# A change to a kernel

A Trainium2 kernel in raw Bass. Each change is traced through the code before it is run; then its result is given, and at the end why.

## The inputs

The reference program's inputs, by name, type and shape:

~~~text
L0_attn_hidden_states: float32 [1, 1024, 256]
L0_attn_Wq: float32 [256, 1024]
L0_attn_Wk: float32 [256, 1024]
L0_attn_Wv: float32 [256, 2048]
L0_attn_Wg: float32 [256, 2048]
L0_attn_Ws: float32 [256, 1024]
L0_attn_Wo: float32 [2048, 256]
L0_attn_g_norm_weight: float32 [128]
L0_ffn_gate_w: float32 [64, 256]
L0_ffn_w13: float32 [64, 256, 256]
L0_ffn_w2: float32 [64, 256, 128]
L1_attn_w_qkv: float32 [768, 256]
L1_attn_w_swiglu: float32 [2048, 256]
L1_attn_w_out: float32 [256, 1024]
L1_ffn_gate_w: float32 [256, 32]
L1_ffn_wg: float32 [32, 256, 96]
L1_ffn_wu: float32 [32, 256, 96]
L1_ffn_wd: float32 [32, 96, 256]
L1_ffn_sg: float32 [256, 192]
L1_ffn_su: float32 [256, 192]
L1_ffn_sd: float32 [192, 256]
~~~

## The kernel

This version passes the check below. Parts that the changes do not touch are left out, as marked.

~~~python
from contextlib import ExitStack
import concourse.bass as bass
from concourse import mybir
F32, F32R, I32 = mybir.dt.float32, mybir.dt.float32r, mybir.dt.int32
ALU = mybir.AluOpType
ACT = mybir.ActivationFunctionType
AX = mybir.AxisListType.X
P = 128
T, D = 1024, 256
TT = T // P
KD = D // P
NP = 8
HALF = T // 2
EPS_LN, EPS_O, EPS_RMS = 1e-5, 1e-5, 1.1920929e-07
E0, TOP0, F0 = 64, 8, 128
E1, TOP1, F1, SH = 32, 6, 96, 2
ESW = 8
WROW = 4 * P + D
CAP, HC = 192, 96
JUNK = E0 * CAP
LISTED = JUNK + T * TOP0
STEPS = 16
EXPERT_PAIRS = E0 // STEPS
EP = E0 + 4
IDX = 2 * (E0 + 6)
RING = 4
USES = [("tr", 8, "A"), ("v", 4, "A"), ("s", 2, "D"), ("k", 2, "A"), ("q", 2, "D"), ("pvT", 2, "D"),
        ("oT", 4, "D"), ("wo", 4, "D"), ("g", 4, "D")]
LAST_USES = [("tr", 8, "A"), ("v", 4, "A"), ("pvT", 2, "D"), ("oT", 4, "D"), ("wo", 4, "D"), ("g", 4, "D"),
             ("oT_end", 4, "D"), ("wo_end", 4, "D")]
def laid_out(uses):
    first, taken_by = {}, []
    for name, n, who in uses:
        first[name] = len(taken_by)
        taken_by += [who] * n
    return first, taken_by
FIRST_USE, TAKEN_BY = laid_out(USES)
LAST_FIRST, LAST_TAKEN_BY = laid_out(LAST_USES)
NG, NGD, NGA = len(TAKEN_BY), TAKEN_BY.count("D"), TAKEN_BY.count("A")
PRO, PRO_D, PRO_A = 6, 4, 2
PASSES = ((1, 0), (0, 1), (0, 0))
class Pair:
    def __init__(self, j, off, experts=False, combine=False):
        self.j, self.off, self.experts, self.combine = j, off, experts, combine
        self.first = isinstance(j, int) and off == 0
        self.last = isinstance(j, int) and off == NP - 1
    def at(self, per, k):
        v = self.off * per + k
        return v if isinstance(self.j, int) else self.j * per + v
    def use(self, name, i=0):
        return (LAST_FIRST if self.last else FIRST_USE)[name] + i
    def full(self, n):
        return self.at(NG, PRO + n + 1)
    def taken(self, n):
        taken_by = LAST_TAKEN_BY if self.last else TAKEN_BY
        who = taken_by[n]
        k = taken_by[:n + 1].count(who)
        return (who, self.at(NGD, PRO_D + k)) if who == "D" else (who, self.at(NGA, PRO_A + k))
def need(eng, sem, value):
    if isinstance(value, int) and value <= 0:
        return
    eng.wait_ge(sem, value)
class Dense:
    def __init__(self, sem, name):
        self.w = [sem(f"{name}_w0"), sem(f"{name}_w1")]
        self.gu, self.sil, self.h, self.y, self.acc, self.hi, self.lo, self.made = (
            sem(f"{name}_{n}") for n in ("gu", "sil", "h", "y", "acc", "hi", "lo", "made"))
def build(nc, x, wqks, wvg, wo, gnw, gate0, w0, wqkv, wsw, gate1, w1, out):
    listed = nc.dram_tensor("listed", (LISTED, 1), I32, kind="Internal").ap()
    xn_rows = nc.dram_tensor("xn_rows", (T, D), F32, kind="Internal").ap()
    y_rows = nc.dram_tensor("y_rows", (JUNK + 1, D), F32, kind="Internal").ap()
    ctx = ExitStack()
    with ctx:
        def sb(name, *shape, dt=F32, stack=ctx):
            return stack.enter_context(nc.sbuf_tensor(name, [P, *shape], dt))
        def sem(name):
            return ctx.enter_context(nc.semaphore(name))
        bank = [ctx.enter_context(nc.psum_tensor(f"bank{i}", [P, 512], F32)) for i in range(8)]
        G = bank[0:2]
        SC, OUT, ST = bank[2], bank[3], bank[4]
        XT, GU, YB = bank[5], bank[6], bank[7]
# ... lines 82 to 90 left out
        acc = sb("acc", TT, D)
        xT_hi, xT_lo = (sb(f"xT_{part}", KD, T, dt=F32R) for part in ("hi", "lo"))
        stats = sb("stats", TT, 6)
        mv = sb("mv", TT, 2)
        veps = sb("veps", TT)
        rstd = sb("rstd", TT)
        gate0_sb = sb("gate0_sb", KD, E0)
        gate1_sb = sb("gate1_sb", KD, E1)
        comb0 = sb("comb0", TT, E0)
        over0 = sb("over0", TT, E0)
        prob = sb("prob", TT, E0)
        left = sb("left", TT, E0)
        chosen = sb("chosen", TT, E0)
        fits = sb("fits", TT, E0)
        top = sb("top", TT, 8)
        w8 = sb("w8", TT, 8)
        slot_i = sb("slot_i", TT, 8, dt=I32)
        row_i = sb("row_i", TT, 8, dt=I32)
        rmax = sb("rmax", TT)
        rsum = sb("rsum", TT)
        over_p = sb("over_p", 1)
        over_i = sb("over_i", 1, dt=I32)
        list_i = sb("list_i", HC, dt=I32)
        list_f = sb("list_f", HC)
        idx = sb("idx", IDX, dt=I32)
        stage = sb("stage", 32, dt=I32)
        wqks_sb = sb("wqks_sb", 3, KD, P)
        wvg_sb = sb("wvg_sb", KD, 2, D)
        wqks_hi, wqks_lo = (sb(f"wqks_{part}", 3, KD, P, dt=F32R) for part in ("hi", "lo"))
        wvg_hi, wvg_lo = (sb(f"wvg_{part}", KD, 2, D, dt=F32R) for part in ("hi", "lo"))
        wo_raw = sb("wo_raw", 2, D)
        wo_sb = sb("wo_sb", 2, D)
        gnw_sb = sb("gnw_sb", 1)
        kT = sb("kT", T)
        qbd = sb("qbd", TT, 2, P)
        pbd = sb("pbd", TT, 2, P)
        ker = sb("ker", TT, 3, P)
        th = sb("th", 2, HALF)
        masked = sb("masked", 2, 2 * P)
        sk_sb = sb("sk_sb", P)
        sv_sb = sb("sv_sb", D)
        mx = sb("mx", 16)
        sm = sb("sm", 16)
        rs = sb("rs", 16)
        ss = sb("ss", 16)
        pw = sb("pw", 16)
        sc16 = sb("sc16", 16)
        o_n = sb("o_n", TT, D)
        room = sb("room", RING * (WROW + 2 * D))
        wex = room[:, 0:RING * WROW].rearrange("p (r n) -> p r n", r=RING)
        xg = room[:, RING * WROW:RING * (WROW + 2 * D)].rearrange("p (r h d) -> p r h d", r=RING, h=2)
        xgT = sb("xgT", 2, KD, CAP)
        sil_s = sb("sil_s", 2, CAP)
        hT_s = sb("hT_s", 2, CAP)
        yg = room[:, 0:2 * TOP0 * D].rearrange("p (a b d) -> p a b d", a=2, b=TOP0)
        first_use = ExitStack()
        eT = sb("eT", T, stack=first_use)
        eTb = sb("eTb", T, stack=first_use)
        zT = sb("zT", T, stack=first_use)
        rT = sb("rT", T, stack=first_use)
        v_sb = sb("v_sb", TT, D, stack=first_use)
        o_sb = sb("o_sb", TT, D, stack=first_use)
        y_sb = sb("y_sb", 2, 2, D, stack=first_use)
        ok = sb("ok", TT, P, stack=first_use)
        goT = sb("goT", 4, T, stack=first_use)
        gT, oT = goT[:, 0:2, :], goT[:, 2:4, :]
        first_use.close()
        w_hi, w_lo = ([sb(f"w_{part}{b}", T, dt=F32R)[:] for b in range(2)] for part in ("hi", "lo"))
        h_hi, h_lo = (sb(f"h_{part}", 2, HALF, dt=F32R)[:] for part in ("hi", "lo"))
        y_hi, y_lo = (sb(f"y_{part}", KD, T, dt=F32R)[:] for part in ("hi", "lo"))
        pv = ok
        comb1 = chosen[:, :, 0:E1 + SH]
        sil = th
        th_rows = th[:].rearrange("p a t -> p (a t)").rearrange("p (c t) -> p c t", c=TT)
        xn, sclip = o_n, zT
        xnT = v_sb[:].rearrange("p c d -> p (c d)").rearrange("p (k t) -> p k t", k=KD)
        qkv_qk = goT.rearrange("p a t -> p (a t)").rearrange("p (c n) -> p c n", c=TT)
        qkv_v = xg.rearrange("p a b d -> p (a b) d")
        junk_q = o_sb[:]
        junk_k = ker[:].rearrange("p c a t -> p (c a t)")[:, 0:TT * D].rearrange("p (c d) -> p c d", c=TT)
        wqkv_sb = wex[:, 2:4, :].rearrange("p a n -> p (a n)")
        wqkv_v = wqkv_sb.rearrange("p (k n) -> p k n", k=KD)
        thq, thT, wcT = v_sb, gT, oT
        h_f32 = kT[:].rearrange("p (a t) -> p a t", a=2)
        wk, wv = o_sb, o_n
        kvT = qbd[:].rearrange("p (k c) h t -> p k (c h t)", k=KD)
        wcum = pbd[:].rearrange("p (k c) h t -> p k (c h t)", k=KD)
        kvcum = ker[:].rearrange("p c a t -> p (c a t)")[:, 0:KD * T].rearrange("p (k t) -> p k t", k=KD)
        yT = kvcum
        names = """s_x s_c s_pool s_dve s_var s_rstd s_xn s_xT s_xTe s_lg s_sh s_ex s_comb s_gw s_wqks s_wvg s_wo s_wos
            s_gfull s_gD s_gA s_e s_eb s_rT s_sc s_mask s_out s_okD s_oA s_st s_stc s_sub s_pv s_th s_ms s_pw s_on
            s_att s_chosen s_rank s_slot s_xnd s_zero s_scat s_listed s_listf s_lT s_idx s_flag s_flagi
            s_T s_Te s_gus s_sl s_hs s_ys s_ye s_cadd s_w8
            s_qkv s_qkve s_qms s_qpw s_thw s_wvv s_t3 s_t3e s_rqk s_done s_gates s_tick s_wh s_wl s_xh s_xl s_half s_yc""".split()
        (s_x, s_c, s_pool, s_dve, s_var, s_rstd, s_xn, s_xT, s_xTe, s_lg, s_sh, s_ex, s_comb, s_gw, s_wqks, s_wvg, s_wo,
         s_wos, s_gfull, s_gD, s_gA, s_e, s_eb, s_rT, s_sc, s_mask, s_out, s_okD, s_oA, s_st, s_stc, s_sub, s_pv, s_th,
         s_ms, s_pw, s_on, s_att, s_chosen, s_rank, s_slot, s_xnd, s_zero, s_scat, s_listed, s_listf, s_lT, s_idx,
         s_flag, s_flagi, s_T, s_Te, s_gus, s_sl, s_hs, s_ys, s_ye, s_cadd, s_w8,
         s_qkv, s_qkve, s_qms, s_qpw, s_thw, s_wvv, s_t3, s_t3e, s_rqk, s_done, s_gates, s_tick, s_wh, s_wl, s_xh, s_xl, s_half, s_yc) = map(sem, names)
        s_we = [sem(f"s_we{i}") for i in range(RING)]
        s_xg = [sem(f"s_xg{i}") for i in range(RING)]
        s_yst = [sem(f"s_yst{i}") for i in range(2)]
        s_yg = [sem(f"s_yg{i}") for i in range(4)]
        fall, dense = Dense(sem, "fall"), Dense(sem, "dense")
        block = ctx.enter_context(nc.Block())
        def score_bank(pair, m):
            return SC if pair.experts or m % 2 == 0 else XT
        def pair_bodies(eng, body):
            with eng.Fori(0, EXPERT_PAIRS) as j:
                body(Pair(j, 1, experts=True))
            with eng.Fori(0, 2) as j:
                body(Pair(j, 1 + EXPERT_PAIRS, combine=True))
            body(Pair(0, NP - 1))
        @block.sync
        def _(sp):
            sp.dma_start(acc[:], x.rearrange("(c p) d -> p c d", p=P)).then_inc(s_x, 16)
            sp.dma_start(wqks_sb[:], wqks[0]).then_inc(s_wqks, 16)
            sp.dma_start(gate0_sb[:], gate0).then_inc(dense.w[0], 16)
            sp.dma_start(gnw_sb[:], gnw).then_inc(s_gw, 16)
            sp.dma_start(gate1_sb[:], gate1).then_inc(dense.w[1], 16)
            sp.wait_ge(s_c, 9)
            sp.dma_start(listed[0:JUNK, :].rearrange("(a b) o -> a (b o)", a=P), zero_i[:]).then_inc(s_zero, 16)
            sp.dma_start(y_rows[JUNK:JUNK + 1, :], pbd[0:1, 0, :, :].rearrange("p a b -> p (a b)")).then_inc(s_zero, 16)
            sp.wait_ge(s_xn, TT)
            sp.dma_start(xn_rows.rearrange("(c p) d -> p c d", p=P), xn[:]).then_inc(s_xnd, 16)
            for e in range(RING):
                sp.dma_start(wex[:, e, :], w0[e]).then_inc(s_we[e], 16)
            def body(pair):
                if not pair.last:
                    sp.wait_ge(s_wl, pair.at(2, 1))
                    sp.wait_ge(s_wqks, pair.at(16, 16))
                    sp.dma_start(wqks_sb[:], wqks[pair.j + (pair.off + 1)]).then_inc(s_wqks, 16)
                if not pair.first:
                    if pair.last:
                        sp.wait_ge(s_wl, pair.at(2, 0))
                    sp.wait_ge(s_wvg, pair.at(16, 0))
                sp.dma_start(wvg_sb[:], wvg[pair.j + pair.off]).then_inc(s_wvg, 16)
                if not pair.first:
                    sp.wait_ge(s_wos, pair.at(1, 0))
                    sp.wait_ge(s_wo, pair.at(16, 0))
                sp.dma_start(wo_raw[:], wo[pair.j + pair.off]).then_inc(s_wo, 16)
                if pair.experts:
                    j = pair.j
                    for s in range(STEPS):
                        sp.wait_ge(s_ye, j * STEPS + (s + 2))
                        rows = y_rows[bass.ds(j * (STEPS * CAP) + s * CAP, CAP), :]
                        sp.dma_start(rows.rearrange("(h p) d -> p h d", h=2), y_sb[0:HC, s % 2, :, :]).then_inc(s_yst[s % 2], 16)
                        sp.wait_ge(s_we[s % RING], j * 64 + (s // RING + 1) * 16)
                        sp.dma_start(wex[:, s % RING, :], w0[j * STEPS + (s + RING)]).then_inc(s_we[s % RING], 16)
            body(Pair(0, 0))
            sp.wait_ge(s_scat, 16 * TT * TOP0)
            sp.dma_start(list_i[:], listed[0:P * HC, :].rearrange("(r p) o -> r (p o)", p=HC)).then_inc(s_listed, 16)
            pair_bodies(sp, body)
            def dense_loads(dn, w, u0, ne, f):
                with sp.Fori(0, ne // 2) as j:
                    for b in range(2):
                        sp.wait_ge(dn.lo, j * 2 + (u0 // 2 + b + 1))
                        sp.wait_ge(dn.w[b], j * 16 + (u0 // 4 + 1) * 16)
                        sp.dma_start(wex[:, b, 0:4 * f + D], w[j * 2 + b]).then_inc(dn.w[b], 16)
            for e in range(RING):
                sp.wait_ge(s_we[e], 16 * (EP // RING))
            for i in range(4):
                sp.wait_ge(s_yg[i], 16 * TOP0 * TT // 4)
            sp.wait_ge(s_cadd, 1 + TT * TOP0)
            sp.wait_ge(s_flagi, 1)
            over = sp.value_load(over_i[0:1, 0:1], min_val=0, max_val=1)
            with sp.If(over > 0):
                for b in range(2):
                    sp.dma_start(wex[:, b, :], w0[b]).then_inc(fall.w[b], 16)
                    sp.wait_ge(fall.w[b], 16)
                dense_loads(fall, w0, 0, E0, F0)
                sp.wait_ge(fall.acc, 2 + 2 * E0)
            sp.dma_start(wqkv_sb, wqkv.rearrange("p k n -> p (k n)")).then_inc(s_gw, 16)
            dense_loads(dense, w1, 0, E1 + SH, F1)
            dense_loads(dense, wsw, 2 * (E1 + SH), ESW, P)
            sp.wait_ge(dense.acc, 2 + 2 * (E1 + SH + ESW))
            sp.dma_start(out.rearrange("(c p) d -> p c d", p=P), acc[:]).then_inc(s_done, 16)
            sp.wait_ge(s_done, 16)
        @block.gpsimd
        def _(pool):
            g = nc.gpsimd
            g.memset(ident[:], 0.0).then_inc(s_pool, 1)
            g.memset(causal[:], 1.0).then_inc(s_pool, 1)
            g.memset(before_t[:], 1.0).then_inc(s_pool, 1)
# ... lines 275 to 293 left out
            def ln_power(n):
                pool.wait_ge(s_var, n + 1)
                g.tensor_tensor(rstd[:], veps[:], neg_half[:, 0:TT], ALU.pow).then_inc(s_rstd, 1)
            ln_power(0)
            pool.wait_ge(s_gw, 16)
            g.tensor_scalar(gnw_sb[:], gnw_sb[:], 0.5, None, ALU.mult).then_inc(s_gates, 1)
            pool.wait_ge(s_gates, 1)
            def split_lo(raw, hi, lo, made):
                pool.wait_ge(s_wh, made)
                g.tensor_tensor(lo[:], raw[:], hi[:], ALU.subtract).then_inc(s_wl, 1)
            def power(pair):
                pool.wait_ge(s_ms, pair.at(1, 0))
                g.tensor_tensor(pw[:], ss[:], neg_half[:], ALU.pow).then_inc(s_pw, 1)
            def keep_e(pair):
                if not pair.first:
                    pool.wait_ge(s_sc, pair.at(16, 0))
                pool.wait_ge(s_e, pair.at(1, 1))
                pool.sem_inc(s_tick, 1)
                g.tensor_copy(eTb[:], eT[:]).then_inc(s_eb, 1)
            def scale_wo(pair):
                pool.wait_ge(s_gfull, pair.full(pair.use("wo", 3)))
                pool.wait_ge(s_wo, pair.at(16, 16))
                g.tensor_tensor(wo_sb[:], wo_raw[:], gnw_sb[:].unsqueeze(2).broadcast_to([P, 2, D]),
                                ALU.mult).then_inc(s_wos, 1)
            def gather_tokens(slot, col):
                for h in range(2):
                    g.indirect_dma_start(xg[0:HC, slot, h, :], None, xn_rows,
                                         bass.IndirectOffsetOnAxis(ap=stage[0:HC, col + h:col + h + 1], axis=0)
                                         ).then_inc(s_xg[slot], 16)
            def body(pair):
# ... lines 324 to 328 left out
                if pair.first:
                    pool.wait_ge(s_zero, 32)
                    pool.wait_ge(s_slot, 1)
                    for c in range(TT):
                        for k in range(TOP0):
                            g.indirect_dma_start(listed, bass.IndirectOffsetOnAxis(ap=slot_i[:, c, k:k + 1], axis=0),
                                                 token_id[:, c:c + 1], None).then_inc(s_scat, 16)
                    scale_wo(pair)
                    return
                if pair.experts:
                    j = pair.j
                    for slot in range(RING):
                        pool.wait_ge(s_xg[slot], j * 128 + (64 if slot == 0 else 32))
                    pool.sem_inc(s_tick, 1)
                    g.tensor_copy(stage[:], idx[:, bass.ds(j * 32 + 2 * (RING + 1), 32)]).then_inc(s_idx, 1)
                    pool.wait_ge(s_idx, j + 3)
                for s in range(STEPS):
                    if pair.experts:
                        slot = (s + 1) % RING
                        pool.wait_ge(s_T, pair.j * STEPS + (s + 2))
                        pool.sem_inc(s_tick, 1)
                        gather_tokens(slot, 2 * s)
                    if s == 3:
# ... lines 352 to 357 left out
            def combine_body(pair):
                j = pair.j
                keep_e(pair)
                pool.wait_ge(s_cadd, j * 32 + 1)
                pool.sem_inc(s_tick, 1)
                g.tensor_copy(stage[:].rearrange("p (a b) -> p a b", b=8), row_i[:, bass.ds(j * 4, 4), :]).then_inc(s_idx, 1)
                pool.wait_ge(s_idx, j + 3 + EXPERT_PAIRS)
                pool.sem_inc(s_tick, 1)
                for q in range(4):
                    for k in range(TOP0):
                        if q >= 2 and k % 4 == 0:
                            pool.wait_ge(s_cadd, j * 32 + (TOP0 * (q - 2) + k + 5))
                            pool.sem_inc(s_tick, 1)
                        g.indirect_dma_start(yg[:, q % 2, k, :], None, y_rows,
                                             bass.IndirectOffsetOnAxis(ap=stage[:, 8 * q + k:8 * q + k + 1], axis=0)
# ... lines 373 to 400 left out
            with pool.Fori(0, 2) as j:
                combine_body(Pair(j, 1 + EXPERT_PAIRS, combine=True))
            body(Pair(0, NP - 1))
            pool.wait_ge(s_ms, NP)
            g.tensor_tensor(pw[:], ss[:], neg_half[:], ALU.pow).then_inc(s_pw, 1)
            def split_weights(dn, u0, ne, f):
                with pool.Fori(0, ne // 2) as j:
                    for b in range(2):
                        pool.wait_ge(dn.hi, j * 2 + (u0 // 2 + b + 1))
                        n = 4 * f + D
                        g.tensor_tensor(w_lo[b][:, 0:n], wex[:, b, 0:n], w_hi[b][:, 0:n], ALU.subtract).then_inc(dn.lo, 1)
# ... lines 412 to 417 left out
            for k in range(KD):
                pool.wait_ge(s_wh, 2 * NP + k + 1)
                g.tensor_tensor(w_lo[k][:, 0:3 * D], wqkv_v[:, k, :], w_hi[k][:, 0:3 * D], ALU.subtract).then_inc(s_wl, 1)
            ln_power(1)
            ln_power(2)
            pool.wait_ge(s_qms, 1)
            g.tensor_tensor(pw[:], ss[:], neg_half[:], ALU.pow).then_inc(s_qpw, 1)
            split_weights(dense, 0, E1 + SH, F1)
            split_weights(dense, 2 * (E1 + SH), ESW, P)
        @block.tensor
        def _(pe):
# ... lines 429 to 433 left out
            def transposed_tokens(n):
                for i in range(4):
                    pe.wait_ge(s_xn, n * TT + 2 * i + 2)
                    for c in range(2):
                        for k in range(KD):
                            o = (c * KD + k) * P
                            last = tr(bank[4 + i][:, o:o + P], xn[:, 2 * i + c, k * P:(k + 1) * P], ident[:])
                    last.then_inc(s_xT, 1)
            def logits(n, gate, ne):
                pe.wait_ge(s_xTe, 4 * n + 4)
                for c in range(TT):
                    for k in range(KD):
                        last = mm(bank[3][:, c * ne:(c + 1) * ne], xnT[:, k, c * P:(c + 1) * P], gate[:, k, :],
                                  start=k == 0, stop=k == KD - 1)
                last.then_inc(s_lg, 1)
                pe.wait_ge(s_xh, 4 * n + 4)
            def g_free(pair, n):
                if n >= 2:
                    who, value = pair.taken(n - 2)
                    pe.wait_ge(s_gD if who == "D" else s_gA, value)
                else:
                    pe.wait_ge(s_gD, pair.at(NGD, PRO_D - 1 + n))
            def split_product(o, terms):
                for i, (lhs, rhs) in enumerate(terms):
                    last = mm(o, lhs, rhs, start=i == 0, stop=i == len(terms) - 1)
                return last
            def project_sqk(i, hf, bk):
                half = slice(hf * HALF, (hf + 1) * HALF)
                last = split_product(bk[:], [((wqks_hi, wqks_lo)[a][:, i, k, :], (xT_hi, xT_lo)[b][:, k, half])
                                             for a, b in PASSES for k in range(KD)])
                last.then_inc(s_gfull, 1)
# ... lines 465 to 467 left out
            logits(0, gate0_sb, E0)
            pe.wait_ge(s_wl, 1)
            pe.wait_ge(s_xl, 4)
            for n in range(PRO):
                if n >= 4:
# ... lines 473 to 485 left out
            def tokens_T(slot, xg_count, par, te):
                pe.wait_ge(s_xg[slot], xg_count)
                if te is not None:
                    pe.wait_ge(s_Te, te)
                for h in range(2):
                    for k in range(KD):
                        o = k * CAP + h * HC
                        last = tr(XT[:, o:o + HC], xg[0:HC, slot, h, k * P:(k + 1) * P], ident[0:HC, 0:HC])
                last.then_inc(s_T, 1)
            def gate_up_s(slot, w_count, par, te, free):
                pe.wait_ge(s_we[slot], w_count)
                pe.wait_ge(s_Te, te)
                if free is not None:
                    pe.wait_ge(s_hs, free)
                for gu in range(2):
                    for k in range(KD):
                        w = (gu * KD + k) * P
                        last = mm(GU[:, gu * CAP:(gu + 1) * CAP], wex[:, slot, w:w + P], xgT[:, par, k, :],
                                  start=k == 0, stop=k == KD - 1)
                last.then_inc(s_gus, 1)
# ... lines 506 to 527 left out
            def body(pair):
# ... lines 529 to 538 left out
                def scores(m, lhs, rhs):
                    before = m if pair.experts else m - 1
                    if not (pair.first and before <= 0):
                        pe.wait_ge(s_mask, pair.at(16, before))
                    if m == 0 and not pair.first and not pair.experts:
                        pe.wait_ge(s_Te, E0 + 2)
                    mm(score_bank(pair, m)[:, 0:2 * P], lhs, rhs, start=True, stop=True).then_inc(s_sc, 1)
                def out_free(m):
                    if m == 0:
                        if not pair.first:
                            pe.wait_ge(s_oA, pair.at(8, 0))
                    elif m <= 8:
                        pe.wait_ge(s_okD, pair.at(8, m))
                    else:
                        pe.wait_ge(s_oA, pair.at(8, m - 8))
                def expert_front(s):
                    tokens_T((s + 2) % RING, j * 128 + ((s + 2) // RING + 1) * 32, s % 2, j * STEPS + (s + 2))
                def expert_back(s):
                    b, par = (s + 1) % RING, s % 2
                    pe.wait_ge(s_hs, j * STEPS + (s + 2))
                    pe.wait_ge(s_ye, j * STEPS + (s + 1))
                    for h in range(2):
                        last = mm(YB[0:HC, h * D:(h + 1) * D], hT_s[:, par, h * HC:(h + 1) * HC],
                                  wex[:, s % RING, 4 * P:4 * P + D], start=True, stop=True)
                    last.then_inc(s_ys, 1)
                    gate_up_s(b, j * 64 + ((s + 1) // RING + 1) * 16, (s + 1) % 2, j * STEPS + (s + 2), j * STEPS + (s + 2))
                def sc_a(c):
                    scores(c, kT[:, c * P:(c + 1) * P], qbd[:, c, :, :])
                sc_a(0)
                for c in range(TT):
# ... lines 569 to 588 left out
                    if pair.experts:
                        expert_back(c)
                pe.wait_ge(s_wl, pair.at(2, 2))
                for i in range(4):
                    n = pair.use("v", i)
# ... lines 594 to 600 left out
                if not pair.last:
                    pe.wait_ge(s_wl, pair.at(2, 3))
                    for i, name in enumerate(("s", "k", "q")):
                        for hf in range(2):
# ... lines 605 to 631 left out
                def sc_b(c):
                    scores(8 + c, eTb[:, c * P:(c + 1) * P], pbd[:, c, :, :])
# ... lines 634 to 680 left out
                def down(j, u, b):
                    pe.wait_ge(dn.h, j * 4 + (u0 + u + 3))
                    pe.wait_ge(dn.acc, j * 4 + (u0 + u + 1))
                    terms = ((h_lo, w_hi[b]), (h_hi, w_lo[b]), (h_hi, w_hi[b]))
                    for c in range(4):
                        yb = bank[4 + (u % 2) * 2 + c // 2]
                        for i, (h, w) in enumerate(terms):
                            last = mm(yb[:, (c % 2) * D:(c % 2 + 1) * D], h[0:f, u % 2, c * P:(c + 1) * P],
                                      w[0:f, 4 * f:4 * f + D], start=i == 0, stop=i == len(terms) - 1)
                    last.then_inc(dn.y, 1)
                gate_up(0, 0, 0, 0)
                def units(j, last):
                    for u in range(4):
                        if u < 3:
                            gate_up(j, u + 1, (u + 1) // 2, (u + 1) % 2)
                        elif not last:
                            gate_up(j, 4, 0, 0)
                        down(j, u, u // 2)
# ... lines 699 to 707 left out
            logits(1, gate1_sb, E1)
            pe.wait_ge(s_wl, 2 * NP + KD)
            pe.wait_ge(s_xl, 8)
            for c in range(TT):
                b0, b1 = (0, 1) if c % 2 == 0 else (2, 7)
                if c >= 2:
                    pe.wait_ge(s_qkve, c - 1)
                for o, cols in ((bank[b0][:], slice(0, 2 * D)), (bank[b1][:, 0:D], slice(2 * D, 3 * D))):
                    last = split_product(o, [((xT_hi, xT_lo)[a][:, k, c * P:(c + 1) * P], (w_hi, w_lo)[b][k][:, cols])
                                             for a, b in PASSES for k in range(KD)])
                last.then_inc(s_qkv, 1)
            for i, (src, made) in enumerate(((thq, s_thw), (wk, s_thw), (wv, s_wvv))):
                if i == 0:
                    pe.wait_ge(s_qkve, TT)
                for q in range(4):
                    pe.wait_ge(made, (2 * q + 2, 2 * q + 10, q + 1)[i])
                    n = 4 * i + q
                    if n >= 4:
                        pe.wait_ge(s_t3e, n - 3)
                    for k in range(KD):
                        for c in range(2):
                            o = (k * 2 + c) * P
                            last = tr(bank[n % 4][:, o:o + P], src[:, 2 * q + c, k * P:(k + 1) * P], ident[:])
                    last.then_inc(s_t3, 1)
            pe.wait_ge(s_t3e, 12)
            pe.wait_ge(s_comb, 1)
            dense_pass(dense, xT_hi, xT_lo, 0, E1 + SH, F1)
            pe.wait_ge(s_yc, 1 + 5 * ((E1 + SH) // 2 - 1))
            dense_pass(dense, y_hi, y_lo, 2 * (E1 + SH), ESW, P)
        @block.scalar
        def _(act):
            A = nc.scalar.activation
            copy = nc.scalar.copy
            def transposed_tokens(n):
                for i in range(4):
                    act.wait_ge(s_xT, 4 * n + i + 1)
                    made = bank[4 + i][:].rearrange("p (c k t) -> p k c t", c=2, k=KD)
                    for dst, done in ((xnT, s_xTe), (xT_hi, s_xh)):
                        copy(dst[:, :, 2 * i * P:(2 * i + 2) * P].rearrange("p k (c t) -> p k c t", c=2),
                             made).then_inc(done, 1)
            act.wait_ge(s_wqks, 16)
            copy(wqks_hi[:], wqks_sb[:]).then_inc(s_wh, 1)
            transposed_tokens(0)
            act.wait_ge(s_sh, 1)
# ... lines 752 to 757 left out
            act.wait_ge(s_wvg, 16)
            copy(wvg_hi[:], wvg_sb[:]).then_inc(s_wh, 1)
            act.wait_ge(s_gfull, PRO)
            act.wait_ge(s_wqks, 32)
            copy(wqks_hi[:], wqks_sb[:]).then_inc(s_wh, 1)
            def tokens_copied(par, t, free):
                act.wait_ge(s_T, t)
                if free is not None:
                    act.wait_ge(s_gus, free)
                copy(xgT[:, par, :, :], XT[:, 0:KD * CAP].rearrange("p (k t) -> p k t", k=KD)).then_inc(s_Te, 1)
            def silu_s(par, gu, free):
                act.wait_ge(s_gus, gu)
                if free is not None:
                    act.wait_ge(s_hs, free)
                A(sil_s[:, par, :], GU[:, 0:CAP], ACT.Tanh, scale=0.5).then_inc(s_sl, 1)
            def body(pair):
# ... lines 774 to 778 left out
                def state(m, dst, src):
                    act.wait_ge(s_st, pair.at(14, m + 1))
                    copy(dst, src).then_inc(s_stc, 1)
                def expert_front(s):
                    tokens_copied(s % 2, j * STEPS + (s + 3), j * STEPS + (s + 1))
                def expert_back(s):
                    silu_s((s + 1) % 2, j * STEPS + (s + 2), j * STEPS + (s + 1))
                for c in range(TT):
# ... lines 787 to 790 left out
                    if c == 1 and not pair.first:
                        act.wait_ge(s_gfull, pair.at(NG, PRO))
                        act.wait_ge(s_wvg, pair.at(16, 16))
                        copy(wvg_hi[:], wvg_sb[:]).then_inc(s_wh, 1)
                    if c == 3 and not (pair.first or pair.last):
                        act.wait_ge(s_wqks, pair.at(16, 32))
                        copy(wqks_hi[:], wqks_sb[:]).then_inc(s_wh, 1)
                    if pair.experts:
                        expert_back(c)
# ... lines 800 to 819 left out
                for c in range(TT):
# ... lines 821 to 828 left out
                    for h in range(2):
                        A((ok[:, c, :], th_rows[:, c, :])[h], OUT[:, h * P:(h + 1) * P], ACT.Square,
                          accum_out=ss[:, 2 * c + h:2 * c + h + 1]
                          ).then_inc(*((s_half, 1) if h == 0 else (s_oA, 1)))
                    if c < TT - 1:
                        state(7 + c, sv_sb[:], ST[:, 0:D])
# ... lines 835 to 841 left out
            def weights_hi(dn, u0, f, j, e):
                act.wait_ge(dn.w[e % 2], j * 16 + (u0 // 4 + e // 2 + 2) * 16)
                act.wait_ge(dn.y, j * 4 + (u0 + 2 * e + 1))
                n = 4 * f + D
                copy(w_hi[e % 2][:, 0:n], wex[:, e % 2, 0:n]).then_inc(dn.hi, 1)
            def dense_pass(dn, u0, ne, f):
                def units(j, last):
                    for u in range(4):
                        act.wait_ge(dn.gu, j * 4 + (u0 + u + 1))
                        act.wait_ge(dn.h, j * 4 + (u0 + u + 1))
                        A(sil[0:f, u % 2, :], bank[(u % 2) * 2][0:f, :], ACT.Silu).then_inc(dn.sil, 1)
                        if u == 0 or (u == 2 and not last):
                            weights_hi(dn, u0, f, j, u // 2 + 1)
                with act.Fori(0, ne // 2 - 1) as j:
                    units(j, False)
                units(ne // 2 - 1, True)
# ... lines 858 to 863 left out
            for k in range(KD):
                copy(w_hi[k][:, 0:3 * D], wqkv_v[:, k, :]).then_inc(s_wh, 1)
            transposed_tokens(1)
            act.wait_ge(s_lg, 2)
            A(prob[:, :, 0:E1], bank[3][:, 0:TT * E1].rearrange("p (c e) -> p c e", c=TT), ACT.Sigmoid).then_inc(s_ex, 1)
            for c in range(TT):
                b0, b1 = (0, 1) if c % 2 == 0 else (2, 7)
                act.wait_ge(s_qkv, c + 1)
                if c == 0:
                    act.wait_ge(s_rstd, 3)
                A(qkv_qk[:, c, :], bank[b0][:], ACT.Copy, scale=rstd[:, c:c + 1])
                for i, junk in enumerate((junk_q, junk_k)):
                    A(junk[:, c, :], bank[b0][:, i * D:(i + 1) * D], ACT.Square, scale=rstd[:, c:c + 1],
                      accum_out=ss[:, 2 * c + i:2 * c + i + 1])
                A(qkv_v[:, c, :], bank[b1][:, 0:D], ACT.Copy, scale=rstd[:, c:c + 1]).then_inc(s_qkve, 1)
            weights_hi(dense, 0, F1, 0, 0)
            act.wait_ge(s_rqk, 1)
            for c in range(TT):
                A(thq[:, c, :], qkv_qk[:, c, 0:D], ACT.Tanh, scale=rs[:, c:c + 1]).then_inc(s_thw, 1)
            for c in range(TT):
                A(wk[:, c, :], qkv_qk[:, c, D:2 * D], ACT.Exp, scale=rs[:, TT + c:TT + c + 1]).then_inc(s_thw, 1)
            act.wait_ge(s_thw, 2 * TT)
            for i, dst in enumerate((thT, wcT, kvT)):
                for q in range(4):
                    n = 4 * i + q
                    act.wait_ge(s_t3, n + 1)
                    copy(dst[:, :, 2 * q * P:(2 * q + 2) * P],
                         bank[n % 4][:].rearrange("p (k t) -> p k t", k=KD)).then_inc(s_t3e, 1)
            dense_pass(dense, 0, E1 + SH, F1)
            weights_hi(dense, 2 * (E1 + SH), P, 0, 0)
            dense_pass(dense, 2 * (E1 + SH), ESW, P)
        @block.vector
        def _(dve):
            V = nc.vector
            links = {"base": 0, "n": 0}
            def link(ins):
                links["n"] += 1
                ins.then_inc(s_dve, 1)
                dve.wait_ge(s_dve, links["base"] + links["n"])
            def wide(col, n):
                return col.unsqueeze(2).broadcast_to([P, col.shape[1], n])
# ... lines 905 to 909 left out
            def layernorm(n):
                for c in range(TT):
                    last = V.bn_stats(stats[:, c, :], acc[:, c, :])
                link(last)
                for c in range(TT):
                    last = V.bn_aggr(mv[:, c, :], stats[:, c, :])
                link(last)
                V.tensor_scalar(veps[:], mv[:, :, 1], EPS_LN, None, ALU.add).then_inc(s_var, 1)
                dve.wait_ge(s_rstd, n + 1)
                for c in range(TT):
                    V.tensor_scalar(xn[:, c, :], acc[:, c, :], mv[:, c, 0:1], rstd[:, c:c + 1],
                                    ALU.subtract, ALU.mult).then_inc(s_xn, 1)
            def split_tokens(n):
                for i in range(4):
                    dve.wait_ge(s_xh, 4 * n + i + 1)
                    cols = slice(2 * i * P, (2 * i + 2) * P)
                    V.tensor_tensor(xT_lo[:, :, cols], xnT[:, :, cols], xT_hi[:, :, cols], ALU.subtract).then_inc(s_xl, 1)
            dve.wait_ge(s_x, 16)
            layernorm(0)
# ... lines 929 to 933 left out
            def clip_s(wait, bk, hf):
                dve.wait_ge(s_gfull, wait)
                V.tensor_scalar(sclip[:, hf * HALF:(hf + 1) * HALF], bk[:], 32.0, -32.0,
                                ALU.min, ALU.max).then_inc(s_gD, 1)
            def place_q(wait, bk, hf):
                dve.wait_ge(s_gfull, wait)
                for h in range(2):
                    r = slice(64 * h, 64 * h + 64)
                    last = V.tensor_scalar(qbd[r, 4 * hf:4 * hf + 4, h, :],
                                           bk[r, :].rearrange("p (c t) -> p c t", c=4), 0.125, None, ALU.mult)
                last.then_inc(s_gD, 1)
            def running_sum():
                link(V.tensor_tensor_scan(zT[:], ones[:], eT[:], 0.0, ALU.mult, ALU.add))
            def reciprocal_z(c):
                V.reciprocal(rT[:, c * P:(c + 1) * P], zT[:, c * P:(c + 1) * P]).then_inc(s_rT, 1)
# ... lines 949 to 992 left out
            link(V.tensor_copy(fits[:], prob[:]))
            def h_s(par, sl, free):
                dve.wait_ge(s_sl, sl)
                if free is not None:
                    dve.wait_ge(s_ys, free)
                V.scalar_tensor_tensor(sil_s[:, par, :], sil_s[:, par, :], 1.0, GU[:, 0:CAP], ALU.add, ALU.mult
                                       ).then_inc(s_w8, 1)
            def expert_h(par, sl, free, seen):
                h_s(par, sl, free)
                dve.wait_ge(s_w8, seen)
                V.tensor_tensor(hT_s[:, par, :], sil_s[:, par, :], GU[:, CAP:2 * CAP], ALU.mult).then_inc(s_hs, 1)
            def gate_and_add(pair, ot, wo_name):
                for i in range(4):
                    n = pair.use(ot, i)
                    dve.wait_ge(s_gfull, pair.full(n))
                    t = 2 * i * P
                    V.tensor_tensor(oT[:, :, t:t + 2 * P], G[n % 2][:].rearrange("p (h t) -> p h t", h=2),
                                    gT[:, :, t:t + 2 * P], ALU.mult).then_inc(s_gD, 1)
                for i in range(4):
                    n = pair.use(wo_name, i)
                    dve.wait_ge(s_gfull, pair.full(n))
                    a = acc[:, 2 * i:2 * i + 2, :]
                    V.tensor_tensor(a, a, G[n % 2][:].rearrange("p (c d) -> p c d", c=2), ALU.add).then_inc(s_gD, 1)
            def root_mean_square(pair, k):
                dve.wait_ge(s_oA, pair.at(TT, TT * k))
                link(V.tensor_tensor(ss[:], ss[:], rs[:], ALU.mult))
                link(V.tensor_tensor(ss[:], ss[:], rs[:], ALU.mult))
                V.tensor_scalar(ss[:], ss[:], 1.0 / 128, EPS_O, ALU.mult, ALU.add).then_inc(s_ms, 1)
            def normalise(pair, k):
                dve.wait_ge(s_pw, pair.at(1, k))
                link(V.tensor_tensor(sc16[:], pw[:], rs[:], ALU.mult))
                V.tensor_tensor(o_n[:].rearrange("p c (h v) -> p (c h) v", h=2),
                                o_sb[:].rearrange("p c (h v) -> p (c h) v", h=2),
                                wide(sc16[:], P), ALU.mult).then_inc(s_on, 1)
            def slot_weights(first, n):
                for k in range(first, first + n):
                    link(V.tensor_tensor(prob[:], left[:], wide(top[:, :, k], E0), ALU.is_equal))
                    link(V.tensor_tensor(prob[:], prob[:], fits[:], ALU.mult))
                    link(V.tensor_reduce(w8[:, :, k], prob[:], AX, ALU.add))
                if first + n == TOP0:
                    link(V.tensor_scalar(w8[:], w8[:], 0.5, None, ALU.mult))
            def body(pair):
                j = pair.j
                def mask(m):
                    dve.wait_ge(s_sc, pair.at(16, m + 1))
                    if m >= 2:
                        dve.wait_ge(s_out, pair.at(16, m - 1))
                    V.tensor_tensor(masked[:, m % 2, :], score_bank(pair, m)[:, 0:2 * P],
                                    causal[:].rearrange("p a b -> p (a b)"), ALU.mult).then_inc(s_mask, 1)
                def expert_back(s):
                    dve.wait_ge(s_ys, j * STEPS + (s + 2))
                    dve.wait_ge(s_yst[s % 2], j * (8 * 16) + (s // 2 + 1) * 16)
                    V.tensor_copy(y_sb[0:HC, s % 2, :, :], YB[0:HC, :].rearrange("p (h d) -> p h d", h=2)).then_inc(s_ye, 1)
                    expert_h((s + 1) % 2, j * STEPS + (s + 2), j * STEPS + (s + 1), j * STEPS + (s + 2))
                def add_results(first, n):
                    for i in range(first, first + n):
                        q, k, t = i // TOP0, i % TOP0, j * 4 + i // TOP0
                        if k % 4 == 0:
                            dve.wait_ge(s_yg[2 * (q % 2) + k // 4], j * 128 + (q // 2 + 1) * 64)
                        dve.wait_ge(s_cadd, j * 32 + (i + 1))
                        a = acc[:, bass.ds(t, 1), :]
                        V.scalar_tensor_tensor(a, yg[:, q % 2, k:k + 1, :], w8[:, bass.ds(t, 1), k], a,
                                               ALU.mult, ALU.add).then_inc(s_cadd, 1)
                mask(0)
                for c in range(TT):
                    if c < TT - 1:
                        mask(c + 1)
                    dve.wait_ge(s_out, pair.at(16, c + 1))
                    V.tensor_tensor(ok[:, c, :], OUT[:, 0:P], ker[:, c, 2, :], ALU.mult).then_inc(s_okD, 1)
                    if pair.experts:
                        expert_back(c)
                    if pair.first:
                        slot_weights(c, 1)
                    if c == 1 and not pair.first:
                        root_mean_square(pair, 0)
                dve.wait_ge(s_okD, pair.at(8, 8))
                slots = ok[:].rearrange("p c (h m) -> p (c h) m", h=2)
                link(V.tensor_reduce(mx[:], slots, AX, ALU.max))
                V.tensor_tensor(slots, slots, wide(mx[:], 64), ALU.subtract).then_inc(s_sub, 1)
                if pair.combine:
                    add_results(0, TOP0 // 2)
                if not pair.last:
                    for hf in range(2):
                        n = pair.use("s", hf)
                        clip_s(pair.full(n), G[n % 2], hf)
                if pair.combine:
                    add_results(TOP0 // 2, TOP0 // 2)
                if not pair.first:
                    normalise(pair, 0)
                dve.wait_ge(s_pv, pair.at(1, 1))
                link(V.tensor_reduce(sm[:], pv[:].rearrange("p c (h m) -> p (c h) m", h=2), AX, ALU.add))
                link(V.reciprocal(rs[:], sm[:]))
                if not pair.last:
                    for hf in range(2):
                        n = pair.use("q", hf)
                        place_q(pair.full(n), G[n % 2], hf)
                for i in range(2):
                    n = pair.use("pvT", i)
                    dve.wait_ge(s_gfull, pair.full(n))
                    for h in range(2):
                        r = slice(64 * h, 64 * h + 64)
                        last = V.tensor_tensor(pbd[r, 4 * i:4 * i + 4, h, :],
                                               G[n % 2][r, :].rearrange("p (c t) -> p c t", c=4),
                                               rT[r, i * HALF:(i + 1) * HALF].rearrange("p (c t) -> p c t", c=4), ALU.mult)
                    last.then_inc(s_gD, 1)
                if pair.first:
                    for n in range(pair.use("oT"), pair.use("g")):
                        dve.wait_ge(s_gfull, pair.full(n))
                        V.tensor_copy(mv[:, n - pair.use("oT"), 0:1], G[n % 2][:, 0:1]).then_inc(s_gD, 1)
                else:
                    gate_and_add(pair, "oT", "wo")
                if not pair.last:
                    dve.wait_ge(s_e, pair.at(1, 2))
                    running_sum()
                for i in range(4):
                    n = pair.use("g", i)
                    h, hf = i // 2, i % 2
                    dve.wait_ge(s_th, pair.at(4, i + 1))
                    V.scalar_tensor_tensor(gT[:, h, hf * HALF:(hf + 1) * HALF], th[:, i % 2, :], 1.0,
                                           G[n % 2][:], ALU.add, ALU.mult).then_inc(s_gD, 1)
                mask(8)
                for c in range(TT):
                    if c < TT - 1:
                        mask(9 + c)
                    if not pair.last:
                        reciprocal_z(c)
                    if pair.combine:
                        add_results(8 + 3 * c, 3)
                    if pair.experts:
                        expert_back(8 + c)
                if pair.last:
                    root_mean_square(pair, 1)
                    normalise(pair, 1)
                    gate_and_add(pair, "oT_end", "wo_end")
                    dve.wait_ge(s_gD, pair.taken(pair.use("wo_end", 3))[1])
            def looped(rounds, make):
                start = links["base"] + links["n"]
                probe = LINKS[make(0)]
                with dve.Fori(0, rounds) as j:
                    links["base"], links["n"] = j * probe + start, 0
                    body(make(j, True))
                    assert links["n"] == probe, links["n"]
                links["base"], links["n"] = 0, start + rounds * probe
            def make_experts(j, pair=False):
                return Pair(j, 1, experts=True) if pair else "experts"
            def make_combine(j, pair=False):
                return Pair(j, 1 + EXPERT_PAIRS, combine=True) if pair else "combine"
            LINKS = {"experts": 7, "combine": 7}
            body(Pair(0, 0))
            dve.wait_ge(s_listed, 16)
            V.tensor_copy(list_f[:], list_i[:]).then_inc(s_listf, 1)
            dve.wait_ge(s_lT, 1)
            V.tensor_copy(idx[0:HC, 0:P], YB[0:HC, 0:P]).then_inc(s_idx, 1)
            expert_h(0, 1, None, 1)
            dve.wait_ge(s_xnd, 16)
            looped(EXPERT_PAIRS, make_experts)
            looped(2, make_combine)
            body(Pair(0, NP - 1))
            for dn in (fall, dense):
                dve.sem_inc(dn.h, 2)
                dve.sem_inc(dn.acc, 2)
            dve.sem_inc(s_att, 1)
            def dense_pass(dn, comb, u0, ne, f, beside=None):
                def make_h(j, u):
                    dve.wait_ge(dn.sil, j * 4 + (u0 + u + 1))
                    dve.wait_ge(dn.y, j * 4 + (u0 + u + 2))
                    V.tensor_tensor(h_f32[0:f, u % 2, :], sil[0:f, u % 2, :], bank[(u % 2) * 2 + 1][0:f, :],
                                    ALU.mult).then_inc(dn.made, 1)
                    dve.wait_ge(dn.made, j * 8 + (2 * (u0 + u) + 1))
                    V.tensor_copy(h_hi[0:f, u % 2, :], h_f32[0:f, u % 2, :]).then_inc(dn.made, 1)
                    dve.wait_ge(dn.made, j * 8 + (2 * (u0 + u) + 2))
                    V.tensor_tensor(h_lo[0:f, u % 2, :], h_f32[0:f, u % 2, :], h_hi[0:f, u % 2, :],
                                    ALU.subtract).then_inc(dn.h, 1)
                def add(j, u):
                    dve.wait_ge(dn.y, j * 4 + (u0 + u + 4))
                    dve.wait_ge(dn.acc, j * 4 + (u0 + u + 1))
                    for c in range(4):
                        yb = bank[4 + (u % 2) * 2 + c // 2][:, (c % 2) * D:(c % 2 + 1) * D]
                        t = (u % 2) * 4 + c
                        if comb is not None:
                            last = V.scalar_tensor_tensor(acc[:, t, :], yb, comb[:, t, bass.ds(j * 2 + u // 2, 1)],
                                                          acc[:, t, :], ALU.mult, ALU.add)
                        else:
                            last = V.tensor_tensor(acc[:, t, :], acc[:, t, :], yb, ALU.add)
                    last.then_inc(dn.acc, 1)
                def units(j, last):
                    for u in range(4):
                        if u < 3 or not last:
                            make_h(j, u + 1)
                        add(j, u)
                        if beside and not last:
                            beside(j, u)
                make_h(0, 0)
                with dve.Fori(0, ne // 2 - 1) as j:
                    units(j, False)
                units(ne // 2 - 1, True)
            over = dve.value_load(over_i[0:1, 0:1], min_val=0, max_val=1)
            with dve.If(over > 0):
                dense_pass(fall, over0, 0, E0, F0)
                dve.wait_ge(fall.acc, 2 + 2 * E0)
# ... lines 1193 to 1216 left out
            V.memset(comb1[:, :, E1:E1 + SH], 1.0).then_inc(s_comb, 1)
            dve.wait_ge(s_qkve, TT)
            V.tensor_scalar(ss[:], ss[:], 1.0 / D, EPS_RMS, ALU.mult, ALU.add).then_inc(s_qms, 1)
            dve.wait_ge(s_qpw, 1)
            pqk = pw[:].rearrange("p (c a) -> p a c", a=2)
            V.tensor_scalar(rs[:, 0:TT], pqk[:, 0, :], 0.5, None, ALU.mult)
            V.tensor_copy(rs[:, TT:2 * TT], pqk[:, 1, :]).then_inc(s_rqk, 1)
            for q in range(4):
                two = slice(2 * q, 2 * q + 2)
                dve.wait_ge(s_thw, TT + 2 * q + 2)
                V.tensor_tensor(wv[:, two, :], wk[:, two, :], qkv_v[:, two, :], ALU.mult).then_inc(s_wvv, 1)
            for k in range(KD):
                dve.wait_ge(s_t3e, 8)
                V.tensor_tensor_scan(wcum[:, k, :], ones[:], wcT[:, k, :], 0.0, ALU.mult, ALU.add)
            for k in range(KD):
                dve.wait_ge(s_t3e, 12)
                last = V.tensor_tensor_scan(kvcum[:, k, :], ones[:], kvT[:, k, :], 0.0, ALU.mult, ALU.add)
            link(last)
            V.tensor_scalar(wcum, wcum, 1e-6, 2.0, ALU.add, ALU.mult).then_inc(s_yc, 1)
            wcum_row, kv_row, thT_row, y_hi_row, y_lo_row = (
                buf.rearrange("p k t -> p (k t)") for buf in (wcum, kvcum, thT, y_hi, y_lo))
            NY = KD * T // ((E1 + SH) // 2 - 1)
            def y_step(j, u):
                a = bass.ds(j * NY, NY)
                dve.wait_ge(s_yc, j * 5 + (u + 1))
                if u == 0:
                    V.reciprocal(wcum_row[:, a], wcum_row[:, a]).then_inc(s_yc, 1)
                elif u == 1:
                    V.tensor_tensor(kv_row[:, a], kv_row[:, a], wcum_row[:, a], ALU.mult).then_inc(s_yc, 1)
                elif u == 2:
                    V.scalar_tensor_tensor(kv_row[:, a], thT_row[:, a], 1.0, kv_row[:, a], ALU.add,
                                           ALU.mult).then_inc(s_yc, 1)
                else:
                    V.tensor_copy(y_hi_row[:, a], kv_row[:, a]).then_inc(s_yc, 1)
                    dve.wait_ge(s_yc, j * 5 + 5)
                    V.tensor_tensor(y_lo_row[:, a], kv_row[:, a], y_hi_row[:, a], ALU.subtract).then_inc(s_yc, 1)
            dense_pass(dense, comb1, 0, E1 + SH, F1, y_step)
            dense_pass(dense, None, 2 * (E1 + SH), ESW, P)
def kernel(**inputs):
# ... lines 1256 to 1259 left out
    def by_k(w):
        return w.reshape(KD, P, -1).transpose(1, 0, 2)
    def by_pair(w):
        return w.reshape(KD, P, NP, -1).transpose(2, 1, 0, 3)
    def by_expert(gate, up, down, pad=0):
        gate, up, down = (np.concatenate([w, np.zeros((pad, *w.shape[1:]), w.dtype)]) for w in (gate, up, down))
        e, _, f = gate.shape
        row = [w.reshape(e, KD, P, f).transpose(0, 2, 1, 3).reshape(e, P, KD * f) for w in (gate, up)]
        low = np.zeros((e, P, D), down.dtype)
        low[:, :f] = down
        return np.concatenate([*row, low], axis=2)
# ... lines 1271 to 1293 left out
    for name, array in arrays.items():
        given[f"in_{name}"] = np.ascontiguousarray(array)
        args.append(nc.dram_tensor(f"in_{name}", array.shape, mybir.dt.from_np(array.dtype), kind="ExternalInput").ap())
    args.append(nc.dram_tensor("result", (T, D), F32, kind="ExternalOutput").ap())
# ... lines 1298 to 1301 left out
~~~

## The check

Each version is built for the chip and then run in the instruction-level simulator with its race detector on. The run must end, and the outputs must be finite and agree with the reference within bounds. A version can fail by a data race, a semaphore race, a deadlock, NaN or inf, wrong values, a read of memory that it has not written, or a refusal by the build. The simulator fills memory that was never written with NaN and refuses most reads of bytes that still belong to an earlier tile.

## Change 1, to the kernel above

~~~diff
--- before.py
+++ after.py
@@ -181,12 +181,14 @@
             s_gfull s_gD s_gA s_e s_eb s_rT s_sc s_mask s_out s_okD s_oA s_st s_stc s_sub s_pv s_th s_ms s_pw s_on
             s_att s_chosen s_rank s_slot s_xnd s_zero s_scat s_listed s_listf s_lT s_idx s_flag s_flagi
             s_T s_Te s_gus s_sl s_hs s_ys s_ye s_cadd s_w8
-            s_qkv s_qkve s_qms s_qpw s_thw s_wvv s_t3 s_t3e s_rqk s_done s_gates s_tick s_wh s_wl s_xh s_xl s_half s_yc""".split()
+            s_qkv s_qkve s_qms s_qpw s_thw s_wvv s_t3 s_t3e s_rqk s_done s_gates s_tick s_wh s_wl s_xh s_xl
+            s_half s_yc""".split()
         (s_x, s_c, s_pool, s_dve, s_var, s_rstd, s_xn, s_xT, s_xTe, s_lg, s_sh, s_ex, s_comb, s_gw, s_wqks, s_wvg, s_wo,
          s_wos, s_gfull, s_gD, s_gA, s_e, s_eb, s_rT, s_sc, s_mask, s_out, s_okD, s_oA, s_st, s_stc, s_sub, s_pv, s_th,
          s_ms, s_pw, s_on, s_att, s_chosen, s_rank, s_slot, s_xnd, s_zero, s_scat, s_listed, s_listf, s_lT, s_idx,
          s_flag, s_flagi, s_T, s_Te, s_gus, s_sl, s_hs, s_ys, s_ye, s_cadd, s_w8,
-         s_qkv, s_qkve, s_qms, s_qpw, s_thw, s_wvv, s_t3, s_t3e, s_rqk, s_done, s_gates, s_tick, s_wh, s_wl, s_xh, s_xl, s_half, s_yc) = map(sem, names)
+         s_qkv, s_qkve, s_qms, s_qpw, s_thw, s_wvv, s_t3, s_t3e, s_rqk, s_done, s_gates, s_tick, s_wh, s_wl, s_xh, s_xl,
+         s_half, s_yc) = map(sem, names)
         s_we = [sem(f"s_we{i}") for i in range(RING)]
         s_xg = [sem(f"s_xg{i}") for i in range(RING)]
         s_yst = [sem(f"s_yst{i}") for i in range(2)]
@@ -1075,8 +1077,6 @@
                     for hf in range(2):
                         n = pair.use("s", hf)
                         clip_s(pair.full(n), G[n % 2], hf)
-                if pair.combine:
-                    add_results(TOP0 // 2, TOP0 // 2)
                 if not pair.first:
                     normalise(pair, 0)
                 dve.wait_ge(s_pv, pair.at(1, 1))
@@ -1101,6 +1101,8 @@
                         V.tensor_copy(mv[:, n - pair.use("oT"), 0:1], G[n % 2][:, 0:1]).then_inc(s_gD, 1)
                 else:
                     gate_and_add(pair, "oT", "wo")
+                if pair.combine:
+                    add_results(TOP0 // 2, TOP0 // 2)
                 if not pair.last:
                     dve.wait_ge(s_e, pair.at(1, 2))
                     running_sum()
~~~

### Trace

1. Hunk by hunk.
 - Hunk 1: the `names` string is re-wrapped; the same names follow `s_xl`.
 - Hunk 2: the unpacking tuple is re-wrapped.
 - Hunk 3: on the vector queue, `add_results(TOP0 // 2, TOP0 // 2)` leaves its place between `clip_s` and `normalise(pair, 0)`. It touches `acc`, `yg`, `w8`, `s_yg`, `s_cadd`.
 - Hunk 4: the same call lands after `gate_and_add(pair, "oT", "wo")` and before `dve.wait_ge(s_e, ...)` and `running_sum()`.

2. Hunks 1 and 2. `.split()` cuts at any whitespace, a newline included, so the list still ends `s_xl`, `s_half`, `s_yc`, and the tuple has the same order. No semaphore changes its owner.

3. Link counts. `looped` asserts `links["n"] == probe` with 7 for combine. `add_results` calls no `link`, so the count is still the `mx` reduce, one in `normalise`, `sm`, `rs`, `running_sum` and the two of `root_mean_square`: seven. The assertion holds.

4. What the moved call does. It runs i = 4..7, so q = 0, k = 4..7, t = `j * 4`. At i = 4 it waits `s_yg[1] >= j*128 + 64` and `s_cadd >= j*32 + 5`; then each add reads and writes `acc[:, t]`. In trip j = 0 the tile is 0; in j = 1 it is tile 4. The `s_cadd` order among the adds is unchanged: 0..3, 4..7, then 8 onward.

5. Can the move starve the gpsimd queue? Gathers q = 2, k = 0 wait `s_cadd >= j*32 + 5`, which adds 0..3 meet. Gathers q = 2, k = 4 wait `j*32 + 9`, which needs add 7, now behind `normalise`, hence behind `s_pw`. If `power(pair)` stood after that gather, the queues would wait on each other. It must stand before q = 3, k = 0 (value 13, adds 8..11 come last); the exact place is in left-out lines of `combine_body`, so this stays open. `scale_wo` waits only for `s_gfull` of the wo product and prepares the following `wo_sb`, so it does not feed this pair's wo products.

6. Neighbours at the new place. Just before it, `gate_and_add` runs `V.tensor_tensor(a, a, G[...], ALU.add).then_inc(s_gD, 1)` on `acc[:, 2*i:2*i+2]`, i = 0..3. Tile 0 belongs to i = 0, tile 4 to i = 2. Does a wait stand between those writes and the add that reads the same tile? The Trainium skill's VectorE page says the drain between two vector operations does not make a same-engine read-after-write safe and that a semaphore is needed; this code does likewise, with `link` and with the `s_cadd` wait before every add.

7. Trip j = 0, tile 0. Uses are laid out tr 0..7, v 8..11, s 12, k 14, q 16, pvT 18, oT 20, wo 24..27, g 28. Before wo i = 2 (n = 26) the vector queue waits `s_gfull` for n = 26. By `g_free`, the tensor queue fills n = 26 only after `pair.taken(24)`, the `s_gD` increment of wo i = 0. So the write of tile 0 is known complete through that chain. Ordered.

8. Trip j = 1, tile 4, off = 5. NG = 32, NGD = 18. The write is wo i = 2, n = 26, whose increment takes `s_gD` to 6*18 + 4 + 13 = 125. The next wait is for `s_gfull` of n = 27, value 6*32 + 6 + 28 = 226. Its filling waits on `taken(25)`, that is `s_gD >= 124`: only wo i = 1. The increment to 125 gates n = 28, the first g product, which is awaited only later through `s_th`.

9. Do the other waits cover it? `s_cadd >= 32 + 5` is met by add 3, which ran before `gate_and_add`. `s_yg[1] >= 192` is met by q = 0 gathers, issued at the start of the gpsimd trip with no tie to wo i = 2. Neither carries the write of tile 4. On silicon the intervening wo i = 3 add may hide it: that page reports one intervening vector operation removed the stale read it measured. It is nevertheless no semaphore edge, and a detector of orderings asks for one.

10. Was the old place covered? There adds 4..7 were followed by the link in `normalise` before `gate_and_add`, and the previous trip's wo writes lay behind `running_sum`'s link. The move loses both for this pair. After the new place, `running_sum` links again, so adds 8 onward are safe.

11. Weighing. The deadlock of step 5 rests on unseen lines and is only possible. The unordered pair on `acc` tile 4 in the second combine trip follows from steps 8 and 9 on every schedule: the wo i = 2 write against the read and write of add 4. The forecast is a data race.

Verdict before the run: it fails with a data race (chance of passing: 13 in 100).

### Result

The version failed with a data race.

~~~text
RaceCondition: Single-core race (core 0)
READ(acc) without proper synchronization with prior op WRITE(acc) which is DVE instruction #768, but this READ is only synchronized with DVE instructions through #767.
Prior Instruction I-6626 : DVE TensorTensor wait:S[s_gfull]>=R[DVE_tmp_6623] out=[dt.float32@acc_set+1024:[[2048, 128], [1, 512]]] in=[dt.float32@acc_set+1024:[[2048, 128], [1, 512]], dt.float32@bank0_set:[[512, 128], [1, 512]]] op=AluOpType.add  update:S[s_gD]++1
Current Instruction I-6635 : DVE TensorScalarPtr out=[dt.float32@acc_set:R[DVE_tmp_6513][[2048, 128], [1, 256]]] in=[dt.float32@room_set+1024:[[5120, 128], [1, 256]], dt.float32@w8_set:R[DVE_tmp_6640][[64, 128], [8, 1]], dt.float32@acc_set:R[DVE_tmp_6513][[2048, 128], [1, 256]]] op0=AluOpType.mult reverse0=False op1=AluOpType.add reverse1=False apply_transpose=False is_tensor_scalar_addr=False is_scalar_tensor_tensor=True is_tensor_tensor_scan=False negate_second_output=False  update:S[s_cadd]++1
~~~

## Trying a fix

Step 8 found it: instruction #768 is the wo write at i = 2 (`acc_set+1024`, `bank0`), the read is add 4 (`room_set+1024`), and #767 is wo i = 1. A repair must await #768; one `s_gD` wait before the moved adds covers all four wo writes.

~~~diff
--- before.py
+++ after.py
@@ -1103,4 +1103,5 @@
                     gate_and_add(pair, "oT", "wo")
                 if pair.combine:
+                    dve.wait_ge(s_gD, pair.taken(pair.use("wo", 3))[1])
                     add_results(TOP0 // 2, TOP0 // 2)
                 if not pair.last:
~~~

In the second trip the wait asks `s_gD` for 6*18 + 4 + 14 = 126, reached only when wo i = 3 completes, so tile 4 is written before add 4 reads it. All counted increments precede the wait on the vector queue and later ones follow it, so neither a deadlock nor a semaphore race arises from it. The unseen place of `power(pair)` remains a risk, but the reported read already lies behind `normalise`, which makes it small. Chance of passing: 92 in 100.

The patched version passed the check.

The run confirms that the wait closes the race and that no deadlock or second fault lay behind it; the patched version was not run on a chip. It cures the fault for the check. In the second trip `s_gD` 125 would suffice, so 126 also holds add 4 until wo i = 3 is complete. The move and both re-wrapped hunks are kept.

## Why change 1 failed

The rule is the one on the Trainium skill's VectorE page: the drain after each vector operation does not make a same-engine read-after-write safe; the check asks for a wait or an explicit drain. Before the change the call stood ahead of this pair's `gate_and_add`, and the earlier pair's wo writes lay behind the link in that pair's `running_sum`.

That page measured one intervening vector operation removing the stale read, and the i = 3 add intervenes, so a chip is likely unharmed (not run).

On a chip. Only the checker objects to this; by the code and the pages no harm to the result on a chip follows (not run).

The trace in hindsight. The forecast was right. Step 8 decided it: 6·18 + 4 + 13 = 125 is needed, but only 124 is proved by `s_gfull` at 226.

Step 5 is false in "`scale_wo` waits only for `s_gfull`": it also has `pool.wait_ge(s_wo, pair.at(16, 16))`. Step 10 is false in "The move loses both for this pair": the previous trip's `running_sum` link still precedes; what is missing is a wait between this pair's wo adds and the moved call.

Step 5's deadlock doubt rested on left-out lines of `combine_body`. The failing run reached an add behind `normalise`, so its `s_pw` wait was met; the patched version also keeps the call after `normalise` and ran to the end.

To carry over. When a read, such as that of a read-modify-write, is moved on one engine's queue, list the latest earlier write of the same bytes and find the wait or explicit drain that proves that very write complete, checking each trip's tile index.
